# Branch networks, expert adapter, attention block and gated response over two tiles

A Trainium2 kernel in raw Bass, and a series of changes to it. Each change is traced through the code, then its result is given.

The kernel processes two tiles of 16 sequences (512 tokens each) through a three-branch layer, an expert adapter, attention with a feed-forward part, and a gated response whose matrix comes from a Gram-Schmidt basis. TensorE fills eight one-bank PSUM tensors, `S_[0]` to `S_[3]`, `B0`, `B1`, `B2` and `G`; ScalarE and VectorE evacuate them to SBUF, GpSimd does SBUF side work, and the sync queue issues the DMAs. Every engine runs its own queue, and named semaphores order producers before readers as well as readers before the next writer of a bank: the `free` pairs of a TensorE call name the reads that must have ended. Within TensorE, matmuls start and complete in program order, as the Trainium skill's page "TensorE: Matmul & The Clock Gate" states. `keep_warm` issues matmuls on `filler` into a bank whose contents are no longer needed, and raises no semaphore.

## The inputs

The reference program's inputs, by name, type and shape:

~~~text
x: float32 [32, 32, 128]
itok_B_0_2: int32 [32]
itok_B_0_15: int32 [32]
condB_gatescore: float32 [32]
condB_safetyscore: float32 [32]
L0_cond_w1_nr: float32 [128, 128]
L0_cond_b1_nr: float32 [128]
L0_cond_w2_nr: float32 [128, 128]
L0_cond_b2_nr: float32 [128]
L0_cond_w1_tsr: float32 [128, 128]
L0_cond_b1_tsr: float32 [128]
L0_cond_w2_tsr: float32 [128, 128]
L0_cond_b2_tsr: float32 [128]
L0_cond_w1_sr: float32 [128, 256]
L0_cond_b1_sr: float32 [256]
L0_cond_w2_sr: float32 [256, 128]
L0_cond_b2_sr: float32 [128]
L0_cond_w3_sr: float32 [128, 128]
L0_cond_b3_sr: float32 [128]
L0_cond_gamma: float32 [128]
L0_cond_beta: float32 [128]
L1_cond_down_W: float32 [32, 128]
L1_cond_down_b: float32 [32]
L1_cond_up_W: float32 [128, 32]
L1_cond_up_b: float32 [128]
L1_cond_expert_W: float32 [16, 32, 32]
L1_cond_expert_b: float32 [16, 32]
L1_cond_domain_emb: float32 [16, 32]
L1_cond_ln_gamma: float32 [128]
L1_cond_ln_beta: float32 [128]
L2_cond_Wq: float32 [128, 128]
L2_cond_bq: float32 [128]
L2_cond_Wk: float32 [128, 128]
L2_cond_bk: float32 [128]
L2_cond_Wv: float32 [128, 128]
L2_cond_bv: float32 [128]
L2_cond_Wo: float32 [128, 128]
L2_cond_bo: float32 [128]
L2_cond_W1: float32 [128, 512]
L2_cond_b1: float32 [512]
L2_cond_W2: float32 [512, 128]
L2_cond_b2: float32 [128]
L2_cond_gamma1: float32 [128]
L2_cond_beta1: float32 [128]
L2_cond_gamma2: float32 [128]
L2_cond_beta2: float32 [128]
L3_cond_U: float32 [128, 32]
L3_cond_V: float32 [128, 32]
L3_cond_safety_bias: float32 [128]
L3_cond_gate_w1: float32 [32, 128]
L3_cond_gate_b1: float32 [32]
L3_cond_gate_w2: float32 [1, 32]
L3_cond_gate_b2: float32 [1]
L3_cond_resp_w: float32 [128, 32]
L3_cond_resp_b: float32 [128]
~~~

## The kernel

This version passes the check below. Parts that the changes do not touch are left out, as marked.

~~~python
from contextlib import ExitStack
import numpy as np
import concourse.bass as bass
from concourse import mybir
F32 = mybir.dt.float32
BF16 = mybir.dt.bfloat16
F16 = mybir.dt.float16
I32 = mybir.dt.int32
ALU = mybir.AluOpType
ACT = mybir.ActivationFunctionType
AX = mybir.AxisListType
P = 128
S = 32
B = 32
NH = 16
DH = P // NH
A = 32
E = 16
EX = E + 2
R = 32
Q = 4
NT = 2
HT = B * S // NT
HB = B // NT
FF = 4
HD = A + Q
EPS = 1e-5
GS_EPS = 1e-8
GS_SKIP = 1e30
OFF = -1e9
MASKED = -1e30
L0_ORDER = (2, 3, 0, 1)
COLS = ["b1_nr", "b1_tsr", "b1_sr0", "b1_sr1", "b2_sr", "gamma0", "beta0", "down_b",
# ... lines 34 to 37 left out
COL = {n: i for i, n in enumerate(COLS)}
ROWS = ["gamma0", "beta0", "up_b", "gamma1", "beta1", "bo", "b2", "resp_b", "safety_bias"]
ROW = {n: i for i, n in enumerate(ROWS)}
def build(nc, src, out_dram):
    with ExitStack() as ctx:
        def sb(name, cols, dt=F32, rows=P):
            return ctx.enter_context(nc.sbuf_tensor(name, [rows, cols], dt))
        def sem(name):
            return ctx.enter_context(nc.semaphore(name))
        def view(t, off, dims, p0=0, rows=P):
            a = t[p0:p0 + rows, off:off + 1]
            return bass.AP(a.tensor, a.offset, [list(a.ap[0])] + [list(d) for d in dims])
# ... lines 50 to 61 left out
        id_pack = sb("id_pack", 2 * B, I32, rows=EX)
        gs_cols = gs_pack[:, 0:2 * R]
        gs_eps = gs_pack[0:2 * R, 2 * R:3 * R]
        gs_eye = gs_pack[0:2 * R, 3 * R:4 * R]
        uvT = gs_pack[0:2 * R, 4 * R:4 * R + P]
        expw = exp_pack[0:EX, 0:A * A]
        expbe = exp_pack[0:EX, A * A:A * A + 2 * P]
        b2c = exp_pack[0:3, A * A + 2 * P:A * A + 3 * P]
        respw = exp_pack[:, A * A + 3 * P:A * A + 4 * P]
        identb = bf_pack[:, 0:P]
        maskl = bf_pack[:, P:2 * P]
        maskr = bf_pack[:, 2 * P:2 * P + S]
        offb = bf_pack[0:3, 2 * P + S:]
        ids_i = id_pack[:, 0:B]
        cond_i = id_pack[0:3, B:2 * B]
        headmask = col[:, COL["head0"]:COL["head0"] + Q]
        keymask = col[:, COL["quad0"]:COL["quad0"] + Q]
        cidx = col[0:3, COL["branch"]:COL["branch"] + 1]
        ids = sb("ids", B, rows=EX)
        onehot = sb("onehot", B, rows=EX)
        condf = sb("condf", B, rows=3)
        chosen = sb("chosen", B * S, rows=3)
        other = sb("other", B, BF16, rows=3)
        half_neg = sb("half_neg", 8)
        half_pos = sb("half_pos", 1, rows=2 * R)
        expbd = sb("expbd", NT * Q * P)
        expb = sb("expb", NT * Q)
        b0u = sb("b0u", P)
        rsb = sb("rsb", P)
        hnr = [sb(f"hnr{t}", HT) for t in range(NT)]
        htsr = [sb(f"htsr{t}", HT) for t in range(NT)]
        hsr = [sb(f"hsr{t}", 2 * HT) for t in range(NT)]
        zsr = [sb(f"zsr{t}", HT) for t in range(NT)]
        y = [sb(f"y{t}", HT) for t in range(NT)]
        n = [sb(f"n{t}", HT) for t in range(NT)]
        st = sb("st", NT * Q * 6)
        mv = sb("mv", NT * Q * 2)
        ve = sb("ve", NT * Q)
        rstd = sb("rstd", NT * Q)
        aF = [sb(f"aF{t}", HT) for t in range(NT)]
        a0T = [sb(f"a0T{t}", HT) for t in range(NT)]
        tmp = [sb(f"tmp{t}", HT) for t in range(NT)]
        hid = [sb(f"hid{t}", P) for t in range(NT)]
        hid2 = [sb(f"hid2{t}", P) for t in range(NT)]
        a1T = [sb(f"a1T{t}", HT) for t in range(NT)]
        hF = [sb(f"hF{t}", HT) for t in range(NT)]
        q32, k32 = hnr, htsr
        qb = [sb(f"qb{t}", Q * HT) for t in range(NT)]
        vbd = [sb(f"vbd{t}", HB * Q * HD) for t in range(NT)]
        mx = [sb(f"mx{t}", Q * HB, BF16) for t in range(NT)]
        ex = [sb(f"ex{t}", Q * HT) for t in range(NT)]
        exT = [sb(f"exT{t}", Q * HT) for t in range(NT)]
        rden = [sb(f"rden{t}", Q * NH) for t in range(NT)]
        cT = [sb(f"cT{t}", HT) for t in range(NT)]
        cF = [sb(f"cF{t}", HT) for t in range(NT)]
        x1 = [sb(f"x1{t}", HT) for t in range(NT)]
        a1bo = [sb(f"a1bo{t}", HT) for t in range(NT)]
        xd = [sb(f"xd{t}", HT) for t in range(NT)]
        fF = hF
        g = ex
        oT = [sb(f"oT{t}", HT) for t in range(NT)]
        oF = cF
        pool_s = [sb(f"pool{t}", HB) for t in range(NT)]
        h1 = [sb(f"h1{t}", HT, rows=R) for t in range(NT)]
        gb2h = sb("gb2h", 1)
        sact = sb("sact", 8)
        smod = sb("smod", 8)
        smod4 = sb("smod4", 8)
        stren = sb("stren", 8)
        res = y
        gsw = sb("gsw", 2 * R, rows=2 * R)
        gsb = [sb(f"gsb{k}", R + 1, rows=2 * R) for k in range(2)]
        gss = sb("gss", R, rows=2 * R)
        gsu = sb("gsu", R, rows=2 * R)
        gsr = sb("gsr", R, rows=2 * R)
        gsc = sb("gsc", R, rows=2 * R)
        gsf = sb("gsf", R, rows=2 * R)
        gse = sb("gse", R, rows=2 * R)
        gsjunk = sb("gsjunk", R, rows=2 * R)
        gsn = sb("gsn", 4, rows=2 * R)
        gst = sb("gst", R, rows=2 * R)
        gstT = sb("gstT", R, rows=2 * R)
        uo = sb("uo", P, rows=R)
        vo = sb("vo", P, rows=R)
        basisT = sb("basisT", P)
        basisR = sb("basisR", P, rows=R)
        t2 = sb("t2", P)
        m3 = sb("m3", P)
        filler = sb("filler", HT, BF16)
        S_ = [ctx.enter_context(nc.psum_tensor(f"S{i}", [P, 512], F32)) for i in range(4)]
        B0 = ctx.enter_context(nc.psum_tensor("B0", [P, 512], F32))
        B1 = ctx.enter_context(nc.psum_tensor("B1", [P, 512], F32))
        B2 = ctx.enter_context(nc.psum_tensor("B2", [P, 512], F32))
        G = ctx.enter_context(nc.psum_tensor("G", [P, 512], F32))
        ld = {k: sem("ld_" + k) for k in ("ids", "col", "bf", "w0", "x0", "w0b", "gs", "ident", "expert",
                                          "x1", "xT", "w1", "rows", "w2", "w3")}
        s = {k: sem(k) for k in (
            "filler_ready",
            "onehot_ready", "chosen_ready", "expert_picked", "expbd_ready",
            "zeroed", "halves_ready", "rowsums_ready", "vones_ready", "ids_step",
            "pre_ready", "h_ready", "pre_z", "z_ready", "y0_ready",
            "y0_sum", "y1_sum", "x1_ready", "a0_tmp", "a0T_ready",
            "aF_pre", "aF_ready", "hF_pre", "hF_ready", "fF_pre", "fF_ready",
            "hid_pre", "hid_ready", "hid2_pre", "hid2_ready", "up_ready", "a1_tmp", "a1_ready",
            "q_pre", "k_pre", "q_ready", "k_ready", "q_split",
            "v_pre", "v_ready", "s_ready", "mx_ready", "s_sub", "ex_ready", "exT_ready",
            "pv_ready", "rden_ready", "ctx_ready", "cF_pre", "cF_ready", "wo_ready",
            "a1bo_ready", "xd_tmp", "xd_ready",
            "ff_pre", "g_ready", "ff_ready", "u_ready", "o_ready", "oF_pre", "oF_ready",
            "pool_pre", "pooled", "h1_pre", "h1_ready", "gate_pre", "gate_act", "mod_ready", "stren_step",
            "stren_ready", "resp_ready", "r_ready", "res_ready", "stored", "gb_ready",
            "gs_gram", "gs_w", "gs_row", "gs_root", "gs_den", "gs_rec", "gs_fac", "gs_two", "gs_sym",
            "gs_tri", "gs_res", "gs_norm", "gs_nroot", "gs_nden", "gs_nrec", "gs_scaled", "gs_turned",
            "gs_q", "gs_uv", "gs_m", "gs_mc",
        )}
        ln = [{k: sem(f"ln{i}_{k}") for k in ("stats", "mv", "ve", "rstd", "n")}
              for i in range(4)]
        ln_source = [y, y, a1T, x1]
        def stepper(one):
            state = [0]
            def gs(n):
                for _ in range(n):
                    one(state[0])
                    state[0] += 1
            return gs
        block = ctx.enter_context(nc.Block())
        @block.sync
        def _(sp):
            def load(dst, what, key):
                sp.dma_start(dst, src[what]).then_inc(ld[key], 16)
            load(w0[:, 0:4 * P], "w0a", "w0")
            load(xF[:, 0:HT], "xFa", "x0")
            load(col[:], "col", "col")
            load(id_pack[:], "ids", "ids")
            load(bf_pack[:], "bf", "bf")
            load(w0[:, 4 * P:9 * P], "w0b", "w0b")
            load(gs_pack[:], "gs", "gs")
            load(ident[:], "ident", "ident")
            load(exp_pack[:], "expert", "expert")
            load(xF[:, HT:2 * HT], "xFb", "x1")
            load(xT[:], "xT", "xT")
            load(w1[:], "w1", "w1")
            load(rows[:], "rows", "rows")
            load(w2[:], "w2", "w2")
            load(w3[:], "w3", "w3")
            stores = ((0, 0, Q), (1, 0, Q // 2), (1, Q // 2, Q))
            for t, c0, c1 in stores:
                sp.wait_ge(s["res_ready"], t * Q + c1)
                sp.dma_start(out_dram[:, t * HT + c0 * P:t * HT + c1 * P],
                             res[t][:, c0 * P:c1 * P]).then_inc(s["stored"], 16)
            sp.wait_ge(s["stored"], 16 * len(stores))
        @block.tensor
        def _(pe):
            mm = nc.tensor.matmul
            def after(free):
                for name, value in free:
                    pe.wait_ge(s[name], value)
            def keep_warm(bank, k, *free):
                after(free)
                for _ in range(k):
                    mm(bank[:], filler[:, 0:P], filler[:], start=True, stop=True)
            def gs_gram():
                pe.wait_ge(ld["gs"], 16)
                for k in range(2):
                    half = slice(k * R, (k + 1) * R)
                    j = mm(G[half, 0:R], gs_cols[:, half], gs_cols[:, half], start=True, stop=True)
                j.then_inc(s["gs_gram"], 1)
            def gs_basis():
                pe.wait_ge(s["gs_turned"], 1)
                for k in range(2):
                    half = slice(k * R, (k + 1) * R)
                    j = mm(G[half, 0:P], gstT[half, :], uvT[half, :],
                           start=True, stop=True)
                j.then_inc(s["gs_q"], 1)
            def pick_experts():
                pe.wait_ge(ld["expert"], 16)
                pe.wait_ge(s["onehot_ready"], 1)
                for o8 in range(A // Q):
                    mm(B2[:, B * o8:B * o8 + B], expw[:, o8 * P:(o8 + 1) * P], onehot[:],
                       start=True, stop=True)
                for k in range(2):
                    i = mm(B2[:, 256:256 + B], expbe[:, k * P:(k + 1) * P], onehot[:],
                           start=(k == 0), stop=(k == 1))
                i.then_inc(s["expert_picked"], 1)
            def L0_first(t, j, *free):
                k = L0_ORDER[j]
                after(free)
                if t == 0:
                    pe.wait_ge(ld["w0"], 16)
                pe.wait_ge(ld["x0" if t == 0 else "x1"], 16)
                i = mm(S_[j][:], w0[:, k * P:(k + 1) * P], xF[:, t * HT:(t + 1) * HT],
                       start=True, stop=(k > 1), skip_group_check=True)
                if k < 2:
                    pe.wait_ge(ld["bf"], 16)
                    pe.wait_ge(s["chosen_ready"], 2)
                    i = mm(S_[j][:], view(offb, k, [(0, P)], rows=3),
                           view(other, t * HB, [(1, HB), (0, S)], rows=3),
                           start=False, stop=True, skip_group_check=True)
                i.then_inc(s["pre_ready"], 1)
            def L0_second(t, *free):
                after(free)
                pe.wait_ge(ld["w0b"], 16)
                pe.wait_ge(ld["bf"], 16)
                pe.wait_ge(s["chosen_ready"], 2)
                mm(B0[:], view(offb, 2, [(0, P)], rows=3),
                   view(other, t * HB, [(1, HB), (0, S)], rows=3), start=True, stop=False,
                   skip_group_check=True)
                pe.wait_ge(s["h_ready"], 4 * t + 2)
                for k in range(2):
                    i = mm(B0[:], w0[:, (6 + k) * P:(7 + k) * P], hsr[t][:, k * HT:(k + 1) * HT],
                           start=False, stop=(k == 1), skip_group_check=True)
                i.then_inc(s["pre_z"], 1)
            def L0_third(t, c0, c1, *free):
                after(free)
                pe.wait_ge(ld["w0b"], 16)
                pe.wait_ge(ld["expert"], 16)
                pe.wait_ge(s["chosen_ready"], 2)
                pe.wait_ge(s["h_ready"], 4 * t + 4)
                for c in range(c0, c1):
                    tok = slice(c * P, (c + 1) * P)
                    o = B1[:, tok]
                    mm(o, chosen[:, (t * Q + c) * P:(t * Q + c + 1) * P], b2c[:],
                       start=(c == 0), stop=False, skip_group_check=True)
                    mm(o, hnr[t][:, tok], w0[:, 4 * P:5 * P], start=False, stop=False,
                       skip_group_check=True)
                    mm(o, htsr[t][:, tok], w0[:, 5 * P:6 * P], start=False, stop=False,
                       skip_group_check=True)
            def L0_third_sr(t):
                pe.wait_ge(s["z_ready"], t + 1)
                for c in range(Q):
                    tok = slice(c * P, (c + 1) * P)
                    i = mm(B1[:, tok], zsr[t][:, tok], w0[:, 8 * P:9 * P], start=False, stop=True,
                           skip_group_check=True)
                i.then_inc(s["y0_ready"], 1)
            def to_F(what, t, *free):
                source, done, signal = {"a": (n, ln[0]["n"], "aF_pre"),
                                        "h": (n, ln[2]["n"], "hF_pre"),
                                        "c": (cT, s["ctx_ready"], "cF_pre"),
                                        "f": (n, ln[3]["n"], "fF_pre"),
                                        "o": (oT, s["o_ready"], "oF_pre")}[what]
                after(free)
                pe.wait_ge(ld["ident"], 16)
                pe.wait_ge(done, t + 1)
                for c in range(Q):
                    i = nc.tensor.transpose(B2[:, c * P:(c + 1) * P],
                                            source[t][:, c * P:(c + 1) * P], ident[:])
                i.then_inc(s[signal], 1)
            def L1_down(t, *free):
                after(free)
                if t == 0:
                    pe.wait_ge(ld["w1"], 16)
                pe.wait_ge(s["aF_ready"], t + 1)
                for c in range(Q):
                    i = mm(S_[0][c * A:(c + 1) * A, 0:P], w1[:, 0:A], aF[t][:, c * P:(c + 1) * P],
                           start=True, stop=True)
                i.then_inc(s["hid_pre"], 1)
            def L1_expert(t, *free):
                after(free)
                pe.wait_ge(s["hid_ready"], t + 1)
                if t == 0:
                    pe.wait_ge(s["expbd_ready"], 5)
                for j in range(Q):
                    sl = slice(j * S, (j + 1) * S)
                    at = (t * Q + j) * P
                    i = mm(S_[1][:, sl], expbd[:, at:at + P], hid[t][:, sl],
                           start=True, stop=True)
                i.then_inc(s["hid2_pre"], 1)
            def L1_up(t, *free):
                after(free)
                pe.wait_ge(s["hid2_ready"], t + 1)
                mm(G[:], hid2[t][:], w1[:, A:A + Q * P], start=True, stop=True)\
                    .then_inc(s["up_ready"], 1)
            def queries(t, *free):
                after(free)
                pe.wait_ge(ld["w2"], 16)
                pe.wait_ge(s["hF_ready"], t + 1)
                mm(B0[:], w2[:, 0:P], hF[t][:], start=True, stop=True).then_inc(s["q_pre"], 1)
            def keys(t, *free):
                after(free)
                pe.wait_ge(ld["w2"], 16)
                pe.wait_ge(s["hF_ready"], t + 1)
                mm(B1[:], w2[:, P:2 * P], hF[t][:], start=True, stop=True).then_inc(s["k_pre"], 1)
            def values(t, *free):
                after(free)
                pe.wait_ge(ld["w2"], 16)
                pe.wait_ge(s["hF_ready"], t + 1)
                for b in range(HB):
                    for h in range(Q):
                        i = mm(G[h * S:(h + 1) * S, b * A:(b + 1) * A],
                               hF[t][:, b * S:(b + 1) * S],
                               view(w2, 2 * P + h * DH, [(A, Q), (1, DH)]), start=True, stop=True)
                i.then_inc(s["v_pre"], 1)
            def scores(t, *free):
                after(free)
                pe.wait_ge(ld["bf"], 16)
                for r in range(Q):
                    rows_ = slice(r * A, (r + 1) * A)
                    mm(S_[r][:], maskl[rows_, :], view(maskr, 0, [(0, HB), (1, S)], r * A, A),
                       start=True, stop=False, skip_group_check=True)
                pe.wait_ge(s["q_split"], t + 1)
                pe.wait_ge(s["k_ready"], t + 1)
                for b in range(HB):
                    sl = slice(b * S, (b + 1) * S)
                    for r in range(Q):
                        rows_ = slice(r * A, (r + 1) * A)
                        i = mm(S_[r][:, sl], qb[t][rows_, b * P:(b + 1) * P], k32[t][rows_, sl],
                               start=False, stop=(b == HB - 1), skip_group_check=True)
                        if b == HB - 1:
                            i.then_inc(s["s_ready"], 1)
            def subtract(t, r):
                pe.wait_ge(s["mx_ready"], 4 * t + r + 1)
                mm(S_[r][:], identb[:], view(mx[t], r * HB, [(1, HB), (0, S)]),
                   start=False, stop=True, skip_group_check=True).then_inc(s["s_sub"], 1)
            def context(t, r, *free):
                after(free)
                pe.wait_ge(s["v_ready"], t + 1)
                pe.wait_ge(s["vones_ready"], t + 1)
                pe.wait_ge(s["exT_ready"], 4 * t + r + 1)
                for b in range(HB):
                    c, j = divmod(b, Q)
                    bank = (B0, B1)[c // 2]
                    at = (c % 2) * Q * HD + r * HD
                    i = mm(bank[j * S:(j + 1) * S, at:at + HD],
                           exT[t][:, r * HT + b * S:r * HT + (b + 1) * S],
                           vbd[t][:, (b * Q + r) * HD:(b * Q + r + 1) * HD],
                           start=True, stop=True, skip_group_check=True)
                i.then_inc(s["pv_ready"], 1)
            def wo(t, *free):
                after(free)
                pe.wait_ge(s["cF_ready"], t + 1)
                for c in range(Q):
                    sl = slice(c * P, (c + 1) * P)
                    i = mm(B0[:, sl], cF[t][:, sl], w2[:, 3 * P:4 * P], start=True, stop=True)
                i.then_inc(s["wo_ready"], 1)
            def ff_in(t, k, *free):
                after(free)
                pe.wait_ge(ld["w3"], 16)
                pe.wait_ge(s["fF_ready"], t + 1)
                mm(S_[k][:], w3[:, k * P:(k + 1) * P], fF[t][:], start=True, stop=True)\
                    .then_inc(s["ff_pre"], 1)
            def ff_out(t, k, *free):
                after(free)
                pe.wait_ge(s["g_ready"], 4 * t + k + 1)
                for c in range(Q):
                    i = mm(B1[:, c * P:(c + 1) * P],
                           g[t][:, k * HT + c * P:k * HT + (c + 1) * P],
                           w3[:, (FF + k) * P:(FF + k + 1) * P],
                           start=(k == 0 and c == 0), stop=(k == FF - 1), skip_group_check=True)
                if k == FF - 1:
                    i.then_inc(s["ff_ready"], 1)
            def pool_sum(t, *free):
                after(free)
                pe.wait_ge(s["o_ready"], t + 1)
                for c in range(Q):
                    i = mm(G[:, c * Q:(c + 1) * Q], oT[t][:, c * P:(c + 1) * P], keymask,
                           start=True, stop=True)
                i.then_inc(s["pool_pre"], 1)
            def gate_hidden(t):
                pe.wait_ge(s["pooled"], t + 1)
                mm(G[0:R, 0:HB], w1[:, A + Q * P:A + Q * P + R], pool_s[t][:], start=True, stop=True)\
                    .then_inc(s["h1_pre"], 1)
            def gate_out(t):
                pe.wait_ge(s["h1_ready"], t + 1)
                for c in range(Q):
                    i = mm(G[:, c:c + 1], h1[t][:, c * P:(c + 1) * P],
                           col[0:R, COL["gate_w2"]:COL["gate_w2"] + 1], start=True, stop=True)
                i.then_inc(s["gate_pre"], 1)
            def response(t, *free):
                after(free)
                pe.wait_ge(s["oF_ready"], t + 1)
                pe.wait_ge(s["gs_mc"], 4)
                for c in range(Q):
                    sl = slice(c * P, (c + 1) * P)
                    i = mm(B0[:, sl], oF[t][:, sl], m3[:], start=True, stop=True)
                i.then_inc(s["resp_ready"], 1)
            def gs_matrix(k):
                if k == 0:
                    pe.wait_ge(s["gs_uv"], 2)
                else:
                    pe.wait_ge(s["gs_mc"], k)
                out, left, right = ((G[:, 0:P], vo, uo), (G[0:R, 0:P], uo[:, 0:R], vo),
                                    (G[:, 0:P], basisR, respw), (G[:, 0:P], basisT, t2))[k]
                mm(out, left[:], right[:], start=True, stop=True).then_inc(s["gs_m"], 1)
            pe.wait_ge(s["filler_ready"], 1)
            keep_warm(S_[0], 8)
            L0_first(0, 0)
            gs_gram()
            L0_first(0, 1)
            L0_first(0, 2)
            L0_first(0, 3)
            L0_second(0)
            pick_experts()
            L0_third(0, 0, Q)
            L0_third_sr(0)
            L0_first(1, 0, ("h_ready", 1))
            L0_first(1, 1, ("h_ready", 2))
            L0_first(1, 2, ("h_ready", 3))
            L0_first(1, 3, ("h_ready", 4))
            to_F("a", 0, ("expbd_ready", 5))
            L0_second(1, ("z_ready", 1))
            L1_down(0, ("h_ready", 5))
            L0_third(1, 0, 1, ("y0_sum", 1))
            L1_expert(0, ("h_ready", 6))
            L0_third(1, 1, 3)
            L1_up(0, ("gs_w", 2))
            L0_third(1, 3, Q)
            L0_third_sr(1)
            to_F("a", 1, ("aF_ready", 1))
            L1_down(1, ("hid_ready", 1))
            L1_expert(1, ("hid2_ready", 1))
            L1_up(1, ("y1_sum", 1))
            to_F("h", 0, ("aF_ready", 2))
            queries(0, ("z_ready", 2))
            keys(0, ("y0_sum", 2))
            values(0, ("y1_sum", 2))
            scores(0, ("hid_ready", 2), ("hid2_ready", 2), ("h_ready", 8))
            to_F("h", 1, ("hF_ready", 1))
            queries(1, ("q_ready", 1))
            keys(1, ("k_ready", 1))
            subtract(0, 0)
            subtract(0, 1)
            subtract(0, 2)
            subtract(0, 3)
            values(1, ("v_ready", 1))
            context(0, 0, ("q_ready", 2), ("k_ready", 2))
            context(0, 1)
            scores(1, ("ex_ready", 4))
            context(0, 2)
            context(0, 3)
            to_F("c", 0, ("hF_ready", 2))
            subtract(1, 0)
            subtract(1, 1)
            subtract(1, 2)
            subtract(1, 3)
            wo(0, ("ctx_ready", 1))
            context(1, 0, ("x1_ready", 1), ("ctx_ready", 1))
            context(1, 1)
            context(1, 2)
            context(1, 3)
            to_F("f", 0, ("cF_ready", 1))
            ff_in(0, 0, ("ex_ready", 5))
            to_F("c", 1, ("fF_ready", 1))
            ff_in(0, 1, ("ex_ready", 6))
            wo(1, ("ctx_ready", 2))
            ff_in(0, 2, ("ex_ready", 7))
            ff_in(0, 3, ("ex_ready", 8))
            ff_out(0, 0, ("ctx_ready", 2))
            ff_out(0, 1)
            ff_out(0, 2)
            ff_out(0, 3)
            to_F("f", 1, ("cF_ready", 2))
            ff_in(1, 0, ("g_ready", 1))
            ff_in(1, 1, ("g_ready", 2))
            to_F("o", 0, ("fF_ready", 2))
            ff_in(1, 2, ("g_ready", 3))
            ff_in(1, 3, ("g_ready", 4))
            gs_basis()
            ff_out(1, 0, ("u_ready", 1))
            gs_matrix(0)
            ff_out(1, 1)
            gs_matrix(1)
            ff_out(1, 2)
            gs_matrix(2)
            ff_out(1, 3)
            gs_matrix(3)
            pool_sum(0, ("gs_mc", 4))
            gate_hidden(0)
            response(0, ("x1_ready", 2))
            gate_out(0)
            to_F("o", 1, ("oF_ready", 1))
            pool_sum(1, ("gate_act", 1))
            response(1, ("r_ready", 1))
            gate_hidden(1)
            gate_out(1)
        @block.scalar
        def _(act):
            def c_(name, r0=0, r1=P):
                return col[r0:r1, COL[name]:COL[name] + 1]
            act.wait_ge(s["filler_ready"], 1)
            for dst, cols in ((expbd, NT * Q * P), (vbd[0], HB * Q * HD), (vbd[1], HB * Q * HD)):
                nc.scalar.copy(dst[:], view(filler, 0, [(0, cols // P), (1, P)]))\
                    .then_inc(s["zeroed"], 1)
            def modulation():
                act.wait_ge(ld["col"], 16)
                nc.scalar.activation(smod[:], col[:, COL["safety0"]:COL["safety0"] + 8], ACT.Tanh,
                                     scale=0.5).then_inc(s["mod_ready"], 1)
            def L0_gelu(t, j):
                k = L0_ORDER[j]
                act.wait_ge(s["pre_ready"], 4 * t + j + 1)
                dst = (hnr[t][:], htsr[t][:], hsr[t][:, 0:HT], hsr[t][:, HT:2 * HT])[k]
                nc.scalar.activation(dst, S_[j][:], ACT.Gelu,
                                     bias=c_(("b1_nr", "b1_tsr", "b1_sr0", "b1_sr1")[k]))\
                    .then_inc(s["h_ready"], 1)
            def L0_second_gelu(t):
                act.wait_ge(s["pre_z"], t + 1)
                nc.scalar.activation(zsr[t][:], B0[:], ACT.Gelu, bias=c_("b2_sr"))\
                    .then_inc(s["z_ready"], 1)
            def evac_n(pre, ready, t, dst, gamma, beta):
                act.wait_ge(s[pre], t + 1)
                nc.scalar.activation(dst, B2[:], ACT.Identity, bias=c_(beta), scale=c_(gamma))\
                    .then_inc(s[ready], 1)
            def evac_a(t):
                evac_n("aF_pre", "aF_ready", t, aF[t][:], "gamma0", "beta0")
            def evac_h(t):
                evac_n("hF_pre", "hF_ready", t, hF[t][:], "gamma2a", "beta2a")
            def evac_f(t):
                evac_n("fF_pre", "fF_ready", t, fF[t][:], "gamma2", "beta2")
            def evac_c(t):
                act.wait_ge(s["cF_pre"], t + 1)
                nc.scalar.activation(cF[t][:], B2[:], ACT.Identity, bias=c_("bv"))\
                    .then_inc(s["cF_ready"], 1)
            def evac_o(t):
                act.wait_ge(s["oF_pre"], t + 1)
                nc.scalar.copy(oF[t][:], B2[:]).then_inc(s["oF_ready"], 1)
            def hid_gelu(t):
                act.wait_ge(s["hid_pre"], t + 1)
                nc.scalar.activation(hid[t][:], S_[0][:, 0:P], ACT.Gelu, bias=c_("down_b"))\
                    .then_inc(s["hid_ready"], 1)
            def evac_q(t):
                act.wait_ge(s["q_pre"], t + 1)
                nc.scalar.activation(q32[t][:], B0[:], ACT.Identity, bias=c_("bq"))\
                    .then_inc(s["q_ready"], 1)
            def evac_k(t):
                act.wait_ge(s["k_pre"], t + 1)
                nc.scalar.activation(k32[t][:], B1[:], ACT.Identity, bias=c_("bk"))\
                    .then_inc(s["k_ready"], 1)
            def evac_v(t):
                act.wait_ge(s["vones_ready"], t + 1)
                act.wait_ge(s["v_pre"], t + 1)
                for h in range(Q):
                    i = nc.scalar.copy(view(vbd[t], h * DH, [(HD, HB * Q), (1, DH)], h * S, S),
                                       view(G, 0, [(DH, HB * Q), (1, DH)], h * S, S))
                i.then_inc(s["v_ready"], 1)
            def exps(t, r):
                act.wait_ge(s["s_sub"], 4 * t + r + 1)
                nc.scalar.activation(ex[t][:, r * HT:(r + 1) * HT], S_[r][:], ACT.Exp,
                                     scale=float(DH) ** -0.5).then_inc(s["ex_ready"], 1)
            def ff_gelu(t, k):
                act.wait_ge(s["ff_pre"], 4 * t + k + 1)
                nc.scalar.activation(g[t][:, k * HT:(k + 1) * HT], S_[k][:], ACT.Gelu,
                                     bias=c_(f"f{k}")).then_inc(s["g_ready"], 1)
            def gate_relu(t):
                act.wait_ge(s["h1_pre"], t + 1)
                nc.scalar.activation(view(h1[t], 0, [(S, HB), (1, S)], rows=R),
                                     view(G, 0, [(1, HB), (0, S)], rows=R), ACT.Relu,
                                     bias=c_("gate_b1", 0, R),
                                     scale=1.0 / S).then_inc(s["h1_ready"], 1)
            def gate_tanh(t):
                act.wait_ge(s["gate_pre"], t + 1)
                if t == 0:
                    act.wait_ge(s["gb_ready"], 1)
                nc.scalar.activation(sact[:, t * Q:(t + 1) * Q], G[:, 0:Q], ACT.Tanh,
                                     bias=gb2h[:], scale=0.5).then_inc(s["gate_act"], 1)
# ... lines 615 to 665 left out
            def gs_step(i):
                pool.wait_ge(s["gs_row"], i + 1)
                nc.gpsimd.tensor_tensor(gss[:, i:i + 1], gsb[i % 2][:, 0:1], half_pos[:], ALU.pow)\
                    .then_inc(s["gs_root"], 1)
            def gs_last_root():
                pool.wait_ge(s["gs_norm"], 1)
                nc.gpsimd.tensor_tensor(gsn[:, 1:2], gsn[:, 0:1], half_pos[:], ALU.pow)\
                    .then_inc(s["gs_nroot"], 1)
# ... lines 674 to 682 left out
            def bc(t_, i=0):
                return view(t_, i * P, [(0, Q), (1, P)])
            def q4(t_):
                return view(t_, 0, [(P, Q), (1, P)])
# ... lines 687 to 694 left out
            def a1_bo(t):
                pool.wait_ge(s["a1_ready"], t + 1)
                nc.gpsimd.tensor_tensor(q4(a1bo[t]), q4(a1T[t]), bc(rows, ROW["bo"]), ALU.add)\
                    .then_inc(s["a1bo_ready"], 1)
            def skip_sum(t):
                pool.wait_ge(s["x1_ready"], t + 1)
                nc.gpsimd.tensor_tensor(xd[t][:], x1[t][:], a1T[t][:], ALU.subtract)\
                    .then_inc(s["xd_tmp"], 1)
                pool.wait_ge(s["xd_tmp"], t + 1)
                nc.gpsimd.tensor_tensor(q4(xd[t]), q4(xd[t]), bc(rows, ROW["b2"]), ALU.add)\
                    .then_inc(s["xd_ready"], 1)
            def value_ones(t):
                pool.wait_ge(s["zeroed"], t + 2)
                pool.wait_ge(ld["col"], 16)
                nc.gpsimd.tensor_copy(view(vbd[t], A, [(HD, HB * Q), (1, Q)]),
                                      view(keymask, 0, [(0, HB * Q), (1, Q)]))\
                    .then_inc(s["vones_ready"], 1)
# ... lines 712 to 756 left out
        def _(dve):
            v = nc.vector
            def gs_start():
                dve.wait_ge(ld["gs"], 16)
                v.tensor_copy(gsw[:, R:2 * R], gs_eye[:]).then_inc(s["gs_w"], 1)
                dve.wait_ge(s["gs_gram"], 1)
                v.tensor_copy(gsw[:, 0:R], G[0:2 * R, 0:R]).then_inc(s["gs_w"], 1)
                dve.wait_ge(s["gs_w"], 2)
                gs_row(0)
            def gs_row(i):
                v.stream_shuffle(gsb[i % 2][:], gsw[:, i:i + R + 1], [i] * R)\
                    .then_inc(s["gs_row"], 1)
# ... lines 769 to 818 left out
            def bc(t_, i=0):
                return view(t_, i * P, [(0, Q), (1, P)])
            def q4(t_):
                return view(t_, 0, [(P, Q), (1, P)])
# ... lines 823 to 837 left out
            def place_experts():
                dve.wait_ge(s["expert_picked"], 1)
                dve.wait_ge(s["zeroed"], 1)
                for c in range(Q):
                    for o4 in range(Q):
                        i = v.tensor_copy(
                            view(expbd, c * A + o4, [(Q * P, NT), (P, Q), (Q, A // Q)], c * A, A),
                            view(B2, c * Q, [(HB, NT), (1, Q), (B, A // Q)], o4 * A, A))
                    i.then_inc(s["expbd_ready"], 1)
                for c in range(Q):
                    i = v.tensor_copy(view(expb, 0, [(Q, NT), (1, Q)], c * A, A),
                                      view(B2, 256 + c * Q, [(HB, NT), (1, Q)], c * A, A))
                i.then_inc(s["expbd_ready"], 1)
            def modulation():
                dve.wait_ge(s["mod_ready"], 1)
                v.tensor_scalar(smod4[:], smod[:], 0.25, 0.25, ALU.mult, ALU.add)\
                    .then_inc(s["stren_step"], 1)
            def sum0(t):
                dve.wait_ge(s["y0_ready"], t + 1)
                if t == 0:
                    dve.wait_ge(ld["xT"], 16)
                v.tensor_tensor(y[t][:], B1[:], xT[:, t * HT:(t + 1) * HT], ALU.add)\
                    .then_inc(s["y0_sum"], 1)
            def hidden2(t):
                dve.wait_ge(s["hid2_pre"], t + 1)
                dve.wait_ge(s["expbd_ready"], 5)
                v.tensor_tensor(view(hid2[t], 0, [(S, Q), (1, S)]),
                                view(S_[1], 0, [(S, Q), (1, S)]),
                                view(expb, t * Q, [(1, Q), (0, S)]), ALU.add)\
                    .then_inc(s["hid2_ready"], 1)
            def sum1(t):
                dve.wait_ge(s["up_ready"], t + 1)
                dve.wait_ge(s["a0T_ready"], t + 1)
                v.tensor_tensor(y[t][:], G[:], a0T[t][:], ALU.add).then_inc(s["y1_sum"], 1)
# ... lines 872 to 880 left out
            def qs_(t_):
                return view(t_, 0, [(S, HB), (1, S)])
            def split_q(t):
                dve.wait_ge(s["q_ready"], t + 1)
                for h in range(Q):
                    i = v.tensor_scalar(view(qb[t], h * S, [(P, HB), (1, S)]), qs_(q32[t]),
                                        headmask[:, h:h + 1], None, ALU.mult)
                i.then_inc(s["q_split"], 1)
            def maxima(t, r):
                dve.wait_ge(s["s_ready"], 4 * t + r + 1)
                v.tensor_reduce(mx[t][:, r * HB:(r + 1) * HB], view(S_[r], 0, [(S, HB), (1, S)]),
                                AX.X, ALU.max, negate=True).then_inc(s["mx_ready"], 1)
            def turn(t, r):
                sl = slice(r * HT, (r + 1) * HT)
                dve.wait_ge(s["ex_ready"], 4 * t + r + 1)
                v.transpose(exT[t][:, sl], ex[t][:, sl]).then_inc(s["exT_ready"], 1)
# ... lines 897 to 908 left out
            def sum_x1(t):
                dve.wait_ge(s["wo_ready"], t + 1)
                dve.wait_ge(s["a1bo_ready"], t + 1)
                v.tensor_tensor(x1[t][:], B0[:], a1bo[t][:], ALU.add).then_inc(s["x1_ready"], 1)
            def gated_sum(t):
                dve.wait_ge(s["ff_ready"], t + 1)
                dve.wait_ge(s["xd_ready"], t + 1)
                v.tensor_tensor(tmp[t][:], B1[:], xd[t][:], ALU.add).then_inc(s["u_ready"], 1)
# ... lines 917 to 924 left out
            def evac_pool(t):
                dve.wait_ge(s["pool_pre"], t + 1)
                v.tensor_copy(pool_s[t][:], G[:, 0:HB]).then_inc(s["pooled"], 1)
            def response_bias(t):
                dve.wait_ge(s["resp_ready"], t + 1)
                v.tensor_tensor(q4(tmp[t]), q4(B0), bc(rsb), ALU.add).then_inc(s["r_ready"], 1)
            def strength(t):
                dve.wait_ge(s["gate_act"], t + 1)
                dve.wait_ge(s["stren_step"], 1)
                sl = slice(t * Q, (t + 1) * Q)
                v.scalar_tensor_tensor(stren[:, sl], sact[:, sl], 1.0, smod4[:, sl], ALU.add,
                                       ALU.mult).then_inc(s["stren_ready"], 1)
# ... lines 937 to 945 left out
            def gs_norms():
                v.tensor_tensor_reduce(gsjunk[:], gsw[:, 0:R], gs_eye[:], 1.0, 0.0, ALU.mult,
                                       ALU.add, gsn[:, 0:1]).then_inc(s["gs_norm"], 1)
            def gs_finish():
# ... lines 950 to 957 left out
                dve.wait_ge(s["gs_scaled"], 1)
                v.transpose(gstT[:], gst[:]).then_inc(s["gs_turned"], 1)
            def gs_vectors():
                dve.wait_ge(s["gs_q"], 1)
                v.tensor_copy(uo[:], G[0:R, 0:P]).then_inc(s["gs_uv"], 1)
                v.tensor_copy(vo[:], G[R:2 * R, 0:P]).then_inc(s["gs_uv"], 1)
            def gs_evac(k):
                dst, n_ = ((basisT, P), (basisR, R), (t2, P), (m3, P))[k]
                dve.wait_ge(s["gs_m"], k + 1)
                v.tensor_copy(dst[:], G[0:n_, 0:P]).then_inc(s["gs_mc"], 1)
# ... lines 968 to 1054 left out
_OUT = "out_0_dram"
def layout(i):
# ... lines 1057 to 1074 left out
    def tokens(a):
        return np.repeat(a.reshape(8, Q), S, axis=1).T
    def padded(a, fill=0.0):
        return np.concatenate([a, np.full(P - len(a), fill, np.float32)])
    cols = {"b1_nr": f["L0_b1_nr"], "b1_tsr": f["L0_b1_tsr"], "b1_sr0": f["L0_b1_sr"][:P],
            "b1_sr1": f["L0_b1_sr"][P:], "b2_sr": f["L0_b2_sr"], "gamma0": f["L0_gamma"],
            "beta0": f["L0_beta"], "down_b": np.tile(f["L1_down_b"], Q),
# ... lines 1082 to 1103 left out
    expert[:EX, A * A:A * A + P] = np.tile(np.concatenate([f["L1_expert_b"], none], 0), Q)
    expert[:EX, A * A + P:A * A + 2 * P] = np.tile(np.concatenate([emb, emb[-1:], emb[:1]], 0), Q)
# ... lines 1106 to 1125 left out
def kernel(**inputs):
# ... lines 1127 to 1130 left out
    src = {k: nc.dram_tensor("in_" + k, a.shape, mybir.dt.from_np(a.dtype), kind="ExternalInput").ap()
           for k, a in arrays.items()}
    out = nc.dram_tensor(_OUT, (P, 8 * P), F32, kind="ExternalOutput").ap()
# ... lines 1134 to 1138 left out
~~~

## The check

Each version is built for the chip and then run in the instruction-level simulator with its race detector on. The run must end, and the outputs must be finite and agree with the reference within bounds. A version can fail by a data race (a PSUM bank conflict among them), a semaphore race, a deadlock, NaN or inf, wrong values, a read of memory that it has not written, or a refusal by the build. The simulator fills memory that was never written with NaN and refuses most reads of bytes that still belong to an earlier tile.

## Change 1, to the kernel above

~~~diff
--- before.py
+++ after.py
@@ -141,8 +141,9 @@
         gsn = sb("gsn", 4, rows=2 * R)
         gst = sb("gst", R, rows=2 * R)
         gstT = sb("gstT", R, rows=2 * R)
-        uo = sb("uo", P, rows=R)
-        vo = sb("vo", P, rows=R)
+        uov = sb("uov", 2 * P, rows=R)
+        uo = uov[:, 0:P]
+        vo = uov[:, P:2 * P]
         basisT = sb("basisT", P)
         basisR = sb("basisR", P, rows=R)
         t2 = sb("t2", P)
@@ -466,6 +467,7 @@
             L1_up(0, ("gs_w", 2))
             L0_third(1, 3, Q)
             L0_third_sr(1)
+            keep_warm(S_[3], 8, ("h_ready", 8))
             to_F("a", 1, ("aF_ready", 1))
             L1_down(1, ("hid_ready", 1))
             L1_expert(1, ("hid2_ready", 1))
@@ -474,6 +476,7 @@
             queries(0, ("z_ready", 2))
             keys(0, ("y0_sum", 2))
             values(0, ("y1_sum", 2))
+            keep_warm(S_[3], 3, ("h_ready", 8))
             scores(0, ("hid_ready", 2), ("hid2_ready", 2), ("h_ready", 8))
             to_F("h", 1, ("hF_ready", 1))
             queries(1, ("q_ready", 1))
@@ -494,10 +497,12 @@
             subtract(1, 2)
             subtract(1, 3)
             wo(0, ("ctx_ready", 1))
+            keep_warm(B2, 2, ("cF_ready", 1))
             context(1, 0, ("x1_ready", 1), ("ctx_ready", 1))
             context(1, 1)
             context(1, 2)
             context(1, 3)
+            keep_warm(B2, 3, ("cF_ready", 1))
             to_F("f", 0, ("cF_ready", 1))
             ff_in(0, 0, ("ex_ready", 5))
             to_F("c", 1, ("fF_ready", 1))
~~~

The change places `uo` and `vo` as two column halves of one buffer `uov`, and adds four `keep_warm` calls, two on `S_[3]` and two on `B2`. Two things are to be checked: whether every `keep_warm` call writes its bank only after the last reader of that bank's earlier contents has finished, and whether `gs_vectors` and `gs_matrix` address the same disjoint halves of `uov`.

Only `L0_gelu` raises `h_ready`, once on completion of each of the 2 × 4 pairs (t, j), so 8 includes `L0_gelu(1, 3)`, the last read of `S_[3]` before `scores(0)`. `L0_third(1, 0, 1, ...)` has already waited for 4 * 1 + 4 = 8. `to_F("c", 0)` is the last write of `B2` with a reader before both of its calls. `evac_c(0)` reads it and raises `cF_ready`; `evac_c(1)` cannot be the first increment, since it needs `cF_pre` 2 and `to_F("c", 1)` is issued later. `wo(0)` already waits for that 1. All four calls write consumed banks, and their waits block nothing new. What they leave is replaced before any read: `scores(0)` opens `S_[3]` with a `start=True` matmul over all 512 columns, and `to_F("f", 0)` rewrites all of `B2`.

In `uov`, `uo` is columns 0-127 and `vo` is columns 128-255, both on partitions 0-31. `gs_vectors` copies `G[0:R, 0:P]` into `uo[:]` and `G[R:2 * R, 0:P]` into `vo[:]`, raising `gs_uv` twice. `gs_matrix(0)` waits for 2 and reads both halves; `gs_matrix(1)`, later on the queue, reads `uo[:, 0:R]`, columns 0-31, and `vo`. Both sides use the same two views, and these share no byte.

Verdict: it passes the check.

Result: the version passed the check.

## Change 2, on top of change 1

~~~diff
--- before.py
+++ after.py
@@ -467,7 +467,6 @@
             L1_up(0, ("gs_w", 2))
             L0_third(1, 3, Q)
             L0_third_sr(1)
-            keep_warm(S_[3], 8, ("h_ready", 8))
             to_F("a", 1, ("aF_ready", 1))
             L1_down(1, ("hid_ready", 1))
             L1_expert(1, ("hid2_ready", 1))
@@ -476,7 +475,6 @@
             queries(0, ("z_ready", 2))
             keys(0, ("y0_sum", 2))
             values(0, ("y1_sum", 2))
-            keep_warm(S_[3], 3, ("h_ready", 8))
             scores(0, ("hid_ready", 2), ("hid2_ready", 2), ("h_ready", 8))
             to_F("h", 1, ("hF_ready", 1))
             queries(1, ("q_ready", 1))
@@ -497,12 +495,10 @@
             subtract(1, 2)
             subtract(1, 3)
             wo(0, ("ctx_ready", 1))
-            keep_warm(B2, 2, ("cF_ready", 1))
             context(1, 0, ("x1_ready", 1), ("ctx_ready", 1))
             context(1, 1)
             context(1, 2)
             context(1, 3)
-            keep_warm(B2, 3, ("cF_ready", 1))
             to_F("f", 0, ("cF_ready", 1))
             ff_in(0, 0, ("ex_ready", 5))
             to_F("c", 1, ("fF_ready", 1))
~~~

The change removes all four added `keep_warm` calls and keeps `uo` and `vo` as column halves of `uov`. Two things are to be checked: whether `gs_matrix` reads from each half of `uov` exactly what `gs_vectors` wrote there, and whether the waits left on `scores(0)` and `to_F("f", 0)` still cover every earlier reader of `S_[3]` and `B2`.

`gs_vectors` issues two VectorE copies: `G[0:R, 0:P]` into `uo[:]`, columns 0-127 of `uov`, and `G[R:2 * R, 0:P]` into `vo[:]`, columns 128-255. Each raises `gs_uv` by one when it completes. `gs_matrix(0)` waits with `pe.wait_ge(s["gs_uv"], 2)`, then reads `vo` and `uo`. `gs_matrix(1)` follows on the same queue and reads `uo[:, 0:R]`, columns 0-31, and `vo`. The copies cover all 2 × 128 columns on 32 partitions, so every element read has been written, and by the copy meant for it.

`scores(0)` keeps `("h_ready", 8)`. That count takes all eight `L0_gelu` completions, among them `L0_gelu(1, 3)`, the last reader of `S_[3]` before `scores(0)`. `to_F("f", 0)` keeps `("cF_ready", 1)`. The last earlier contents of `B2` are from `to_F("c", 0)`, which itself waited for `hF_ready` 2, and are read by `evac_c(0)`; `evac_c(1)` needs `cF_pre` 2, which `to_F("c", 1)` raises later, so the first increment is `evac_c(0)`. The removed calls raised no semaphore, and nothing read their products.

Verdict: it passes the check.

Result: the version passed the check.

## Change 3, to the kernel above

~~~diff
--- before.py
+++ after.py
@@ -230,7 +230,7 @@
                 pe.wait_ge(s["gs_turned"], 1)
                 for k in range(2):
                     half = slice(k * R, (k + 1) * R)
-                    j = mm(G[half, 0:P], gstT[half, :], uvT[half, :],
+                    j = mm(G[0:R, k * P:(k + 1) * P], gstT[half, :], uvT[half, :],
                            start=True, stop=True)
                 j.then_inc(s["gs_q"], 1)
             def pick_experts():
@@ -466,6 +466,7 @@
             L1_up(0, ("gs_w", 2))
             L0_third(1, 3, Q)
             L0_third_sr(1)
+            keep_warm(S_[3], 8, ("h_ready", 8))
             to_F("a", 1, ("aF_ready", 1))
             L1_down(1, ("hid_ready", 1))
             L1_expert(1, ("hid2_ready", 1))
@@ -474,6 +475,7 @@
             queries(0, ("z_ready", 2))
             keys(0, ("y0_sum", 2))
             values(0, ("y1_sum", 2))
+            keep_warm(S_[3], 3, ("h_ready", 8))
             scores(0, ("hid_ready", 2), ("hid2_ready", 2), ("h_ready", 8))
             to_F("h", 1, ("hF_ready", 1))
             queries(1, ("q_ready", 1))
@@ -494,10 +496,12 @@
             subtract(1, 2)
             subtract(1, 3)
             wo(0, ("ctx_ready", 1))
+            keep_warm(B2, 2, ("cF_ready", 1))
             context(1, 0, ("x1_ready", 1), ("ctx_ready", 1))
             context(1, 1)
             context(1, 2)
             context(1, 3)
+            keep_warm(B2, 3, ("cF_ready", 1))
             to_F("f", 0, ("cF_ready", 1))
             ff_in(0, 0, ("ex_ready", 5))
             to_F("c", 1, ("fF_ready", 1))
~~~

The change makes `gs_basis` write its two products side by side in columns of `G[0:R]`, and adds four `keep_warm` calls on `S_[3]` and `B2`. Two things are to be checked: whether the `h_ready` and `cF_ready` counts cover every pending read of the banks that `keep_warm` overwrites, and whether `gs_vectors` reads both products of `gs_basis` from where they are written in `G`.

`L0_third(1, 0, 1, ...)` already waits for `h_ready` 8, all eight `L0_gelu` calls, so `S_[3]` is free at its two added calls. `wo(0)` already waits for `cF_ready` 1; its first increment is `evac_c(0)`, since `evac_c(1)` needs the later `to_F("c", 1)`. These calls hold.

In `gs_basis`, `gstT[half, :]` starts at partition 0 for k = 0 and 32 for k = 1, with 32 rows and 32 columns: two row tiles of one tiling mode. Both outputs now lie in `G[0:R]`, columns 0-127 and 128-255, which is one bank and one quadrant. `gs_turned` is awaited before both and nothing stands between them. The Trainium skill's page "PSUM — Partial Sum Buffer" says that different row tiles may not write one bank and quadrant together, and reports an error from 4 fp32 columns; here there are 128. The two writes race.

A second fault comes later, behind `gs_q`: `gs_vectors` still copies `G[R:2 * R, 0:P]` into `vo`, where `values(1)` output remains instead of the second product.

Verdict: it fails with a data race.

Result: the version failed with a data race.

~~~text
PsumBankConflict: PSUM bank conflict (core 0): PE WRITE(G) and the earlier PE WRITE(G) both use PSUM bank 7, partitions 0-31, and nothing orders them: the earlier instruction is PE instruction #577 and engine PE is only synchronized with PE instructions through #568. PSUM collision: two Tensor Engine matmuls from different row tiles (stationary operands at SBUF partitions 0 and 32, tiling mode 32x32) write the same PSUM bank quadrant (partitions 0-31 and 0-31) without ordering. The PE array runs different row tiles of one tiling mode concurrently; on trn2 this is NRT error 1004 (PSUM_COLLISION) at 4 or more fp32 columns per matmul and silently wrong sums at 1-2 columns. Order the two with a semaphore wait, or put them on different banks. (neuron-cc's scheduler fences such pairs, in a pass concourse does not run; Tile serializes the accesses to each PSUM bank.)
[cut]
~~~

## Change 4, to the kernel above

~~~diff
--- before.py
+++ after.py
@@ -466,6 +466,7 @@
             L1_up(0, ("gs_w", 2))
             L0_third(1, 3, Q)
             L0_third_sr(1)
+            keep_warm(S_[3], 8, ("h_ready", 8))
             to_F("a", 1, ("aF_ready", 1))
             L1_down(1, ("hid_ready", 1))
             L1_expert(1, ("hid2_ready", 1))
@@ -474,6 +475,7 @@
             queries(0, ("z_ready", 2))
             keys(0, ("y0_sum", 2))
             values(0, ("y1_sum", 2))
+            keep_warm(S_[3], 3, ("h_ready", 8))
             scores(0, ("hid_ready", 2), ("hid2_ready", 2), ("h_ready", 8))
             to_F("h", 1, ("hF_ready", 1))
             queries(1, ("q_ready", 1))
@@ -494,10 +496,12 @@
             subtract(1, 2)
             subtract(1, 3)
             wo(0, ("ctx_ready", 1))
+            keep_warm(B2, 2, ("cF_ready", 1))
             context(1, 0, ("x1_ready", 1), ("ctx_ready", 1))
             context(1, 1)
             context(1, 2)
             context(1, 3)
+            keep_warm(B2, 3, ("cF_ready", 1))
             to_F("f", 0, ("cF_ready", 1))
             ff_in(0, 0, ("ex_ready", 5))
             to_F("c", 1, ("fF_ready", 1))
~~~

The change adds four `keep_warm` calls to the tensor queue, two writing `S_[3]` after `h_ready` 8 and two writing `B2` after `cF_ready` 1. Two things are to be checked: whether `evac_c(0)` is the last reader of `B2` before both `keep_warm` calls there, and whether the first matmuls of `scores(0)` replace everything that `keep_warm` leaves in `S_[3]`.

TensorE writes `B2` through `to_F("h", 1)`, `to_F("c", 0)`, the two added calls and `to_F("f", 0)`, in that order. `to_F("c", 0)` waits for `hF_ready` 2, so its transposes are the only contents still to be read, and `evac_c(0)` reads them. `cF_ready` is raised in `evac_c` alone, and `evac_c(1)` needs `cF_pre` 2 from `to_F("c", 1)`, issued after `to_F("f", 0)`. So `cF_ready` 1 means that `evac_c(0)` has finished, and both calls wait for it. `wo(0)` had already waited for it, so no new block arises. `to_F("f", 0)` then rewrites all 4 × 128 = 512 columns of `B2`, as `to_F("c", 0)` did over `to_F("h", 1)`.

Both calls on `S_[3]` follow `h_ready` 8, the completion of all eight `L0_gelu` reads. `scores(0)` then issues, for r = 3, a matmul with `start=True` over `S_[3][:]`: 128 partitions by 16 × 32 = 512 columns, the whole bank. It clears the written bits and overwrites; the later matmuls with `start=False` add to the mask alone. Matmuls complete in program order, so nothing from `filler` survives to `maxima(0, 3)`.

Verdict: it passes the check.

Result: the version passed the check.

## Change 5, on top of change 4

~~~diff
--- before.py
+++ after.py
@@ -466,7 +466,6 @@
             L1_up(0, ("gs_w", 2))
             L0_third(1, 3, Q)
             L0_third_sr(1)
-            keep_warm(S_[3], 8, ("h_ready", 8))
             to_F("a", 1, ("aF_ready", 1))
             L1_down(1, ("hid_ready", 1))
             L1_expert(1, ("hid2_ready", 1))
@@ -496,7 +495,6 @@
             subtract(1, 2)
             subtract(1, 3)
             wo(0, ("ctx_ready", 1))
-            keep_warm(B2, 2, ("cF_ready", 1))
             context(1, 0, ("x1_ready", 1), ("ctx_ready", 1))
             context(1, 1)
             context(1, 2)
~~~

The change removes the `keep_warm` calls after `L0_third_sr(1)` and after `wo(0)`, leaving those before `scores(0)` and before `to_F("f", 0)`. Two things are to be checked: whether no result still needed lies in `B2` when the call after `context(1, 3)` overwrites it, and whether `scores(0)` starts its accumulation in `S_[3]` free of the `keep_warm` products.

Between `to_F("c", 0)` and the call after `context(1, 3)`, the TensorE queue holds `subtract(1, 0)` to `subtract(1, 3)`, `wo(0)` and the four `context(1, r)` calls. They write `S_[0]` to `S_[3]`, `B0` and `B1`, never `B2`. `B2` thus holds only the transposes of `to_F("c", 0)`. `evac_c(0)` copies them to `cF[0]` and raises `cF_ready` to 1, which the call waits for; `evac_c(1)` depends on the later `to_F("c", 1)` and cannot supply that count. What the call overwrites already lies in SBUF. `to_F("f", 0)` then rewrites 4 × 128 = 512 columns.

The call before `scores(0)` waits for `h_ready` 8, so all eight `L0_gelu` reads are over. For r = 3, the mask matmul of `scores(0)` has `start=True` and covers 128 partitions and 16 × 32 = 512 columns. It comes later in program order, clears the bank's written bits and overwrites every element. The score matmuls with `start=False` then add to the mask only, so no `filler` product enters the sum.

Verdict: it passes the check.

Result: the version passed the check.
